# A change to a kernel

A Trainium2 kernel in Tile for eight cores. Each change is traced through the code before it is run; then its result is given, and at the end why.

## The inputs

From the reference program:

~~~python
kernel_name = 'mk_decoder_postln_d1_seqx_r8_0bb897'
~~~

The reference program's inputs, by name, type and shape, before any split over the cores:

~~~text
x: bfloat16 [8, 256, 128]
ctx_1024: bfloat16 [8, 1601, 128]
L0_attn_Wq: bfloat16 [128, 128]
L0_attn_Wk: bfloat16 [128, 128]
L0_attn_Wv: bfloat16 [128, 128]
L0_attn_Wp: bfloat16 [128, 128]
L0_attn_pos_emb_k: bfloat16 [256, 8]
L0_xattn_Wq: bfloat16 [128, 128]
L0_xattn_Wk: bfloat16 [128, 128]
L0_xattn_Wv: bfloat16 [128, 128]
L0_xattn_Wo: bfloat16 [128, 128]
L0_ffn_Wr: bfloat16 [128, 8]
L0_ffn_W1: bfloat16 [8, 128, 512]
L0_ffn_W2: bfloat16 [8, 512, 128]
~~~

## The kernel

This version passes the check below.

~~~python
from concourse import mybir
import concourse.bass as bass
from concourse.libnrt import PhysicalAddress, get_dma_mask_from_physical, logical_to_physical_core_id
BF = mybir.dt.bfloat16
F32 = mybir.dt.float32
F16 = mybir.dt.float16
U32 = mybir.dt.uint32
AF = mybir.ActivationFunctionType
OP = mybir.AluOpType
AX = mybir.AxisListType
PSUM = bass.MemoryType.PSUM
END = object()
GROUP = [list(range(8))]
C = 128
NCH = 2
NB = C // 16
NKT = 13
PREP = (1, 1, 1, 1, 1, 0, 1, 1, 1, 0, 1, 0, 0, 0, 0, 0, 1, 1, 0, 0, 2)
NEXT = (0, 0, 0, 0, 0, 0, 0, 0, 0, 0, 1, 0, 1, 0, 1, 1, 1, 1, 2, 1, 0)
EARLY = 3
SC = 1.0 / (8.0 ** 0.5)
_DBG = False
def input_shard_spec():
    s = ("core_a", "core_b", "hbm")
    return {"x": (s, None, None), "ctx_1024": (s, None, None)}
def kernel(tc, ins, outs):
    nc = tc.nc
    with tc.tile_pool(name="cp", bufs=1) as cp, tc.tile_pool(
        name="wp", bufs=2
    ) as wp, tc.tile_pool(
        name="big", bufs=3, space=PSUM
    ) as pbig, tc.tile_pool(name="ms", bufs=1, space=PSUM) as pms, tc.tile_pool(
        name="ac", bufs=1, space=PSUM
    ) as pac:
        with tc.manual_schedule(engines={mybir.EngineType.PE}):
            _body(tc, nc, ins, outs, cp, wp, pbig, pms, pac)
def _body(tc, nc, ins, outs, cp, wp, pbig, pms, pac):
    V, S, G, T = nc.vector, nc.scalar, nc.gpsimd, nc.tensor
    def dump(name, ap):
        if _DBG:
            d = nc.dram_tensor("dbg_" + name, list(ap.shape), ap.dtype)
            nc.sync.dma_start(out=d[:], in_=ap)
    def load(eng, n, src, shape):
        t = cp.tile(shape, BF, name=n)
        eng.dma_start(out=t[:], in_=src)
        return t
    x_tok = load(nc.sync, "x_tok", ins["x"][0].rearrange("(c p) d -> p c d", p=C), [C, NCH, 128])
    wq = load(nc.scalar, "wq", ins["L0_attn_Wq"][:, :], [128, 128])
    wk = load(nc.sync, "wk", ins["L0_attn_Wk"][:, :], [128, 128])
    posn = load(nc.scalar, "posn", ins["L0_attn_pos_emb_k"].rearrange("(t p) d -> p t d", p=128), [128, 2, 8])
    wv = load(nc.sync, "wv", ins["L0_attn_Wv"][:, :], [128, 128])
    ctx = cp.tile([128, NKT, 128], BF, name="ctx")
    cin = ins["ctx_1024"][0]
    nc.sync.dma_start(out=ctx[:, 0:12, :], in_=cin[0:1536, :].rearrange("(p k) d -> p k d", p=128))
    xk = load(nc.scalar, "xk", ins["L0_xattn_Wk"][:, :], [128, 128])
    nc.sync.dma_start(out=ctx[0:65, 12, :], in_=cin[1536:1601, :])
    xv = load(nc.sync, "xv", ins["L0_xattn_Wv"][:, :], [128, 128])
    wr = load(nc.sync, "wr", ins["L0_ffn_Wr"][:, :], [128, 8])
    warm = cp.tile([128, 512], BF, name="warm")
    V.memset(warm[:], 0.0)
    tab = cp.tile([1, 8], F32, name="tab")
    S.activation(tab[:], warm[0:1, 0:8], AF.Exp)
    pwm = pac.tile([128, 512], F32, name="pwm", tag="acc")
    def spin(n):
        for _ in range(n):
            T.matmul(pwm[:], warm[:, 0:128], warm[:], start=True, stop=True)
    idb = cp.tile([128, 128], BF, name="idb")
    idf = cp.tile([128, 128], F32, name="idf")
    idh = cp.tile([128, 128], F16, name="idh")
    G.memset(idf[:], 1.0)
    G.affine_select(out=idf[:], in_=idf[:], pattern=[[-1, 128]], compare_op=OP.is_equal, fill=0.0, base=0, channel_multiplier=1)
    V.tensor_copy(idb[:], idf[:])
    r4 = cp.tile([8, 4, 32], BF, name="r4")
    G.memset(r4[:], 1.0)
    G.affine_select(out=r4[:], in_=r4[:], pattern=[[-8, 4], [1, 32]], compare_op=OP.is_equal, fill=0.0, base=0, channel_multiplier=-1)
    mj = cp.tile([128, 16], F32, name="mj")
    G.memset(mj[:], SC)
    G.affine_select(out=mj[:], in_=mj[:], pattern=[[8, 16]], compare_op=OP.is_ge, fill=0.0, base=-120, channel_multiplier=1)
    G.affine_select(out=mj[:], in_=mj[:], pattern=[[-8, 16]], compare_op=OP.is_ge, fill=0.0, base=127, channel_multiplier=-1)
    m16 = cp.tile([128, 16], F32, name="m16")
    G.memset(m16[:], 1.0)
    G.affine_select(out=m16[:], in_=m16[:], pattern=[[-8, 16]], compare_op=OP.is_ge, fill=0.0, base=0, channel_multiplier=1)
    G.affine_select(out=m16[:], in_=m16[:], pattern=[[8, 16]], compare_op=OP.is_ge, fill=0.0, base=7, channel_multiplier=-1)
    mh = cp.tile([128, 8, 16], BF, name="mh")
    V.tensor_tensor(out=mh[:], in0=m16[:, 0:8].unsqueeze(2).broadcast_to([128, 8, 16]), in1=m16[:, 8:16].unsqueeze(2).broadcast_to([128, 8, 16]), op=OP.add)
    WqS = cp.tile([128, 4, 4, 8, 4], BF, name="WqS")
    xq = load(nc.gpsimd, "xq", ins["L0_xattn_Wq"][:, :], [128, 128])
    wp_ = load(nc.gpsimd, "wp_", ins["L0_attn_Wp"][:, :], [128, 128])
    xo = load(nc.gpsimd, "xo", ins["L0_xattn_Wo"][:, :], [128, 128])
    G.memset(WqS[:], 0.0)
    vs = cp.tile([128, 2, 16, 17], BF, name="vs")
    G.memset(vs[:, :, :, 16:17], 1.0)
    v2 = cp.tile([128, NKT, 16, 9], BF, name="v2")
    G.memset(v2[:, :, :, 8:9], 1.0)
    epsc = cp.tile([C, 1], F32, name="epsc")
    G.memset(epsc[:], -0.5)
    spin(4)
    xT = cp.tile([128, 256], BF, name="xT")
    px = pms.tile([128, 256], BF, name="px", tag="ms")
    for c in range(NCH):
        T.transpose(px[:, c * C:(c + 1) * C], x_tok[:, c, :], idb[:])
    V.tensor_copy(xT[:], px[:])
    pw = pbig.tile([128, 3, 128], BF, name="pw", tag="big")
    T.transpose(pw[:, 0, :], wq[:], idb[:])
    WqT = cp.tile([128, 128], BF, name="WqT")
    V.tensor_copy(WqT[:], pw[:, 0, :])
    wqR = cp.tile([128, 16, 16, 8], BF, name="wqR")
    for g in range(2):
        V.tensor_copy(wqR[:, g * 8:g * 8 + 8], WqT[:, g * 64:g * 64 + 64].rearrange("p (h d) -> p h d", d=8).unsqueeze(2).broadcast_to([128, 8, 16, 8]))
    eT = cp.tile([8, 512], BF, name="eT")
    ptx = cp.tile([128, 496], BF, name="ptx")
    kh = cp.tile([128, 256], BF, name="kh")
    kl = cp.tile([128, 256], BF, name="kl")
    WkT = cp.tile([128, 128], BF, name="WkT")
    WvT = cp.tile([128, 128], BF, name="WvT")
    V.tensor_copy(idh[:], idf[:])
    def prefix():
        T.transpose(pw[:, 1, :], wk[:], idb[:])
        S.copy(WkT[:], pw[:, 1, :])
        pet = pac.tile([8, 256], BF, name="pet", tag="acc")
        for t in range(2):
            T.transpose(pet[:, t * 128:(t + 1) * 128], posn[:, t, :], idb[:])
        for o, n, i0 in ((127, 128, 128), (255, 128, 0), (0, 127, -128), (383, 128, -127)):
            src = pet[:, i0:i0 + n] if i0 >= 0 else pet[:, -i0:1 - i0].broadcast_to([8, n])
            S.activation(eT[:, o:o + n], src, AF.Copy, scale=2.0)
        pk = pms.tile([128, 256], F32, name="pk", tag="ms")
        T.matmul(pk[:], WkT[:], xT[:], start=True, stop=True)
        S.copy(kh[:], pk[:])
        V.tensor_tensor(out=kl[:], in0=pk[:], in1=kh[:], op=OP.subtract)
        yield
        pp = pac.tile([128, 496], F32, name="pp", tag="acc")
        for k in range(4):
            for g in range(4):
                jr = 4 * g + k
                T.matmul(pp[32 * g:32 * g + 32, :], r4[:, k, :], eT[:, jr:jr + 496], start=(k == 0), stop=(k == 3), skip_group_check=True, tile_position=(0, 32 * g))
        S.copy(ptx[:], pp[:])
        yield
    def late_consts():
        negm = cp.tile([128, 1], F32, name="negm")
        V.tensor_reduce(out=negm[:], in_=idf[:, 1:128:4], axis=AX.X, op=OP.add, negate=True)
        tri = cp.tile([C, C], BF, name="tri")
        G.memset(tri[:], 1.0)
        G.affine_select(out=tri[:], in_=tri[:], pattern=[[1, C]], compare_op=OP.is_ge, fill=0.0, base=0, channel_multiplier=-1)
        ones = cp.tile([C, C], BF, name="ones")
        G.memset(ones[:], 1.0)
        iot = cp.tile([C, 8], F32, name="iot")
        G.iota(iot[:], pattern=[[1, 8]], base=0, channel_multiplier=0, allow_small_or_imprecise_dtypes=True)
        rlt = cp.tile([8, 8, 8], F32, name="rlt")
        G.memset(rlt[:], 1.0)
        G.affine_select(out=rlt[:], in_=rlt[:], pattern=[[1, 8], [-1, 8]], compare_op=OP.is_gt, fill=0.0, base=0, channel_multiplier=0)
        pid = G.partition_id()
        before = cp.tile([8, 8], F32, name="before")
        G.tensor_copy(before[:], rlt[:].rearrange("a p r -> a (p r)")[:, bass.ds(pid * 8, 8)])
        return negm, tri, ones, iot, before
    negm, tri, ones, iot, before = late_consts()
    WF = cp.tile([128, 2, 128], F32, name="WF")
    wrF = cp.tile([128, 8], F32, name="wrF")
    ctxT = cp.tile([128, NKT * 128], BF, name="ctxT")
    NK = 1536 + 65
    kS = cp.tile([128, 4, NK], BF, name="kS")
    onek = cp.tile([32, NK], BF, name="onek")
    G.memset(onek[:], 1.0)
    kT = [cp.tile([128, 1024], BF, name="kTa"), cp.tile([128, NK - 1024], BF, name="kTb")]
    XkT = cp.tile([128, 128], BF, name="XkT")
    XvT = cp.tile([128, 128], BF, name="XvT")
    XqT = cp.tile([128, 128], BF, name="XqT")
    km = cp.tile([128, 7], F32, name="km")
    w12 = []
    def prep():
        pw = pac.tile([128, 6, 128], BF, name="pw2", tag="acc")
        T.transpose(pw[:, 0, :], xk[:], idb[:])
        T.transpose(pw[:, 1, :], xv[:], idb[:])
        T.transpose(pw[:, 5, :], wv[:], idb[:])
        S.copy(XkT[:], pw[:, 0, :])
        pc = pbig.tile([128, 1024], BF, name="pc", tag="big")
        for kt in range(8):
            T.transpose(pc[:, kt * 128:kt * 128 + 128], ctx[:, kt, :], idb[:])
        S.copy(ctxT[:, 0:1024], pc[:])
        yield
        pc = pms.tile([128, NK - 1024], BF, name="pc1", tag="ms")
        for kt in range(8, NKT):
            m = 128 if kt < 12 else 65
            T.transpose(pc[:, (kt % 8) * 128:(kt % 8) * 128 + m], ctx[0:m, kt, :], idb[0:m, 0:m])
        S.copy(ctxT[:, 1024:NK], pc[:])
        S.copy(XvT[:], pw[:, 1, :])
        S.copy(WvT[:], pw[:, 5, :])
        yield
        for half in range(2):
            o, n = (0, 1024) if half == 0 else (1024, NK - 1024)
            pq = pbig.tile([128, 1024], F32, name="pq", tag="big")
            for a in range(0, n, 512):
                b = min(n, a + 512)
                T.matmul(pq[:, a:b], XkT[:], ctxT[:, o + a:o + b], start=True, stop=True)
            S.copy(kT[half][:], pq[:, 0:n])
            for c in range(4):
                for t in range(2):
                    (nc.sync if t else nc.gpsimd).dma_start(out=kS[t:128:4, c, o:o + n], in_=kT[half][32 * c:32 * c + 32, :])
            yield
        for t in range(2, 4):
            nc.sync.dma_start(out=kS[t:128:4, :, :], in_=onek[:].unsqueeze(1).broadcast_to([32, 4, NK]))
        w12.append(load(nc.sync, "w1", ins["L0_ffn_W1"].rearrange("e d f -> d e f"), [128, 8, 512]))
        w12.append(load(nc.sync, "w2", ins["L0_ffn_W2"].rearrange("e (t f) d -> f e t d", f=128), [128, 8, 4, 128]))
        pv = pms.tile([128, 2, 128], F32, name="pv", tag="ms")
        for t in range(2):
            T.matmul(pv[:, t, :], xT[:, t * 128:(t + 1) * 128], WvT[:], start=True, stop=True)
        pvr = pv[:].rearrange("p t (h d) -> p t h d", d=8)
        S.copy(vs[:, :, :, 0:8], pvr)
        V.tensor_tensor(out=vs[:, :, :, 8:16], in0=pvr, in1=vs[:, :, :, 0:8], op=OP.subtract)
        yield
        T.transpose(pw[:, 2, :], xq[:], idb[:])
        T.transpose(pw[:, 3, :], wp_[:], idb[:])
        T.transpose(pw[:, 4, :], xo[:], idb[:])
        for u in range(2):
            S.copy(WqS[:, :, :, :, u], pw[:, 2, :].rearrange("p (c r d) -> p c r d", c=4, d=8))
        S.copy(XqT[:], pw[:, 2, :])
        S.copy(WF[:], pw[:, 3:5, :])
        G.tensor_copy(wrF[:], wr[:])
        yield
        for k0 in range(0, NKT, 4):
            nk = min(4, NKT - k0)
            m = 128 if nk == 4 else 65
            pq = pbig.tile([128, 4, 128], F32, name="pqv", tag="big")
            for k in range(nk):
                T.matmul(pq[0:m, k, :], ctxT[:, (k0 + k) * 128:(k0 + k) * 128 + m], XvT[:], start=True, stop=True)
            if k0 == 4:
                for j, part in enumerate([kT[0][:, 256 * a:256 * a + 256] for a in range(4)] + [kT[1][:, 0:289], kT[1][:, 289:577], km[:, 0:6]]):
                    V.tensor_reduce(out=km[:, j:j + 1], in_=part, axis=AX.X, op=OP.max, apply_absolute_value=True)
            S.copy(v2[0:m, k0:k0 + nk, :, 0:8], pq[0:m, 0:nk, :].rearrange("p k (h d) -> p k h d", d=8))
            yield
    unsafe = [cp.tile([1, 1], mybir.dt.int32, name=f"unsafe_{i}") for i in range(NCH)]
    accs = [None] * NCH
    crossing = []
    x1 = [cp.tile([C, 128], F32, name=f"x1_{i}") for i in range(NCH)]
    qS = [cp.tile([128, 4, C], BF, name=f"qS_{i}") for i in range(NCH)]
    x2 = [cp.tile([C, 128], F32, name=f"x2_{i}") for i in range(NCH)]
    oh = cp.tile([C, NCH, 8], BF, name="oh")
    ohf = cp.tile([C, NCH, 8], F32, name="ohf")
    x22 = [cp.tile([C, 128], F32, name=f"x22_{i}") for i in range(NCH)]
    ohT = cp.tile([8, NCH, C], F32, name="ohT")
    lim = cp.tile([C, NCH], F32, name="lim")
    fo = [cp.tile([C, 128], F32, name=f"fo_{i}") for i in range(NCH)]
    call = cp.tile([8, 8, 1], F32, name="call")
    land = cp.tile([C, NCH, 8, 128], BF, name="land")
    mine = [cp.tile([C, 128], BF, name=f"mine_{i}") for i in range(NCH)]
    G.memset(land[:], 0.0)
    def layernorm(dst, src):
        st = wp.tile([C, 6], F32, name="bnst")
        mv = wp.tile([C, 2], F32, name="bnmv")
        rs = wp.tile([C, 1], F32, name="bnrs")
        V.bn_stats(out=st[:], in_=src)
        V.bn_aggr(out=mv[:], in_=st[:])
        V.tensor_scalar(out=rs[:], in0=mv[:, 1:2], scalar1=1e-5, scalar2=None, op0=OP.add)
        G.tensor_tensor(out=rs[:], in0=rs[:], in1=epsc[:], op=OP.pow)
        V.tensor_scalar(out=dst, in0=src, scalar1=mv[:, 0:1], scalar2=rs[:], op0=OP.subtract, op1=OP.mult)
    def attn_out(pa, k, res, dst, sp=0):
        rd = wp.tile([C, 16], F32, name=f"rd{k}")
        V.reciprocal(out=rd[:], in_=pa[:, :, 8 if k else 16])
        rb = rd[:].unsqueeze(2).broadcast_to([C, 16, 8])
        y = wp.tile([C, 16, 8], F32, name=f"y{k}")
        if k == 0:
            V.tensor_reduce(out=y[:], in_=pa[:, :, 0:16].rearrange("p h (u d) -> p h d u", u=2), axis=AX.X, op=OP.add)
            V.tensor_tensor(out=y[:], in0=y[:], in1=rb, op=OP.mult)
        else:
            V.tensor_tensor(out=y[:], in0=pa[:, :, 0:8], in1=rb, op=OP.mult)
        hot(2 * sp)
        yield
        pyt = pms.tile([128, C], F32, name="pyt", tag="ms")
        T.transpose(pyt[:], y[:].rearrange("p h d -> p (h d)"), idf[:])
        yT = wp.tile([128, C], F32, name=f"yT{k}")
        V.tensor_copy(yT[:], pyt[:])
        hot(sp)
        yield
        pr = pms.tile([C, 128], F32, name="pr", tag="ms")
        T.matmul(pr[:], yT[:], WF[:, k, :], start=True, stop=True)
        hot(6 * sp)
        xr = wp.tile([C, 128], F32, name=f"xr{k}")
        V.tensor_tensor(out=xr[:], in0=pr[:], in1=res, op=OP.add)
        layernorm(dst, xr[:])
    def self_chunk(i):
        cs = slice(i * C, (i + 1) * C)
        HB = NB // 2
        qb = [wp.tile([128, HB, 16, 16], F16, name=f"qb{z}") for z in range(2)]
        qm = [wp.tile([128, 2, HB, 8, 16], BF, name=f"qm{z}") for z in range(2)]
        pq = pms.tile([128, C], F32, name="pqs", tag="ms")
        T.matmul(pq[:], WqT[:], xT[:, cs], start=True, stop=True)
        qh = wp.tile([128, C], BF, name="qh")
        ql = wp.tile([128, C], BF, name="ql")
        V.tensor_scalar(out=qh[:], in0=pq[:], scalar1=SC, scalar2=None, op0=OP.mult)
        V.scalar_tensor_tensor(out=ql[:], in0=pq[:], scalar=SC, in1=qh[:], op0=OP.mult, op1=OP.subtract)
        def mask_q(z):
            for u, q in enumerate((qh, ql)):
                (G if i else V).tensor_tensor(
                    out=qm[z][:, u],
                    in0=q[:, z * 64:z * 64 + 64].rearrange("p (b j) -> p b j", j=16).unsqueeze(2).broadcast_to([128, HB, 8, 16]),
                    in1=mh[:].unsqueeze(1).broadcast_to([128, HB, 8, 16]),
                    op=OP.mult,
                )
        def mask_qb(z, h0, n, src):
            V.tensor_tensor(
                out=qb[z][:, :, h0:h0 + n, :].rearrange("p b h j -> p h b j"),
                in0=src[:, :, z * 64:z * 64 + 64].rearrange("p h (b j) -> p h b j", j=16),
                in1=mj[:].unsqueeze(1).unsqueeze(1).broadcast_to([128, n, HB, 16]),
                op=OP.mult,
            )
        mask_q(0)
        yield
        for g in range(2):
            pqb = pbig.tile([128, 8, C], F32, name="pqb", tag="big")
            for h in range(8):
                T.matmul(pqb[:, h, :], wqR[:, g * 8 + h].rearrange("p j d -> p (j d)"), xT[:, cs], start=True, stop=True)
            for z in range(2):
                mask_qb(z, g * 8, 8, pqb)
            yield
        mask_q(1)
        et = wp.tile([128, 2, 16, C], F16, name="et")
        def flip(u, e):
            pt = (pms if (i == 0 and u < 3) or crossing else pbig).tile([128, 2, 2, 2, 128], F16, name="pt", tag="ms" if (i == 0 and u < 3) or crossing else "big")
            for t in range(2):
                for b2 in range(2):
                    for hh in range(2):
                        T.transpose(pt[:, t, b2, hh, :], e[:, hh, b2, t * 128:(t + 1) * 128], idh[:])
            ev = et[:].rearrange("p t h (b j) -> p t b h j", j=16)
            for t in range(2):
                V.tensor_copy(ev[:, t, u * 2:u * 2 + 2], pt[:, t].rearrange("p b g (h j) -> p b (g h) j", j=16))
        prev = None
        for u in range(NB // 2):
            pbt = pbig.tile([128, 2, 2, 256], F32, name="pb0", tag="big")
            pb = [pbt[:, 0], pbt[:, 1]]
            for b2 in range(2):
                b = u * 2 + b2
                s0 = i * C + b * 16
                for hh in range(2):
                    T.matmul(pb[hh][:, b2, :], qb[b // HB][:, b % HB, hh * 8:hh * 8 + 8, :].rearrange("p h j -> p (h j)"), ptx[:, 240 - s0:496 - s0], start=(b2 == 0), stop=False, skip_group_check=True)
            yield
            for b2 in range(2):
                b = u * 2 + b2
                for k, (qi, kk) in enumerate(((0, kh), (1, kh), (0, kl))):
                    for hh in range(2):
                        p = slice(hh * 64, hh * 64 + 64)
                        T.matmul(pb[hh][:, b2, :], qm[b // HB][p, qi, b % HB].rearrange("p h j -> p (h j)"), kk[p, :], start=False, stop=(k == 2), skip_group_check=True)
            e = wp.tile([128, 2, 2, 256], F16, name="e")
            mx = [wp.tile([128, 2], F32, name=f"mx{hh}") for hh in range(2)]
            for hh in range(2):
                V.tensor_reduce(out=mx[hh][:], in_=pb[hh], axis=AX.X, op=OP.max, negate=True)
            for hh in range(2):
                for b2 in range(2):
                    S.activation(e[:, hh, b2, :], pb[hh][:, b2, :], AF.Exp, bias=mx[hh][:, b2:b2 + 1])
            yield
            if prev is not None:
                flip(*prev)
                yield
            prev = (u, e)
        flip(*prev)
        yield
        if crossing:
            yield
        pa = pms.tile([C, 16, 17], F32, name="pa", tag="ms")
        for h in range(16):
            for t in range(2):
                T.matmul(pa[:, h, :], et[:, t, h, :], vs[:, t, h, :], start=(t == 0 and h == 0), stop=(t == 1), skip_group_check=True)
        yield
        for _ in attn_out(pa, 0, x_tok[:, i, :], x1[i][:]):
            yield
            if crossing:
                yield
        yield
        if crossing:
            yield
        px1 = pms.tile([128, C], F32, name="px1", tag="ms")
        T.transpose(px1[:], x1[i][:], idf[0:C, 0:C])
        x1T = wp.tile([128, 2, C], BF, name="x1T")
        V.tensor_copy(x1T[:, 0], px1[:])
        V.tensor_tensor(out=x1T[:, 1], in0=px1[:], in1=x1T[:, 0], op=OP.subtract)
        yield
        if crossing:
            yield
        pqp = (pms if i else pac).tile([128, C], F32, name="pqp", tag="ms" if i else "acc")
        T.matmul(pqp[:], XqT[:], x1T[:, 0], start=True, stop=True)
        qk = wp.tile([128, 1], F32, name="qk")
        V.tensor_reduce(out=qk[:], in_=pqp[:], axis=AX.X, op=OP.max, apply_absolute_value=True)
        V.tensor_tensor(out=qk[:], in0=qk[:], in1=km[:, 6:7], op=OP.mult)
        if crossing:
            yield
            yield
        def bound():
            pb = (pms if i else pac).tile([1, 16], F32, name="pbd", tag="ms" if i else "acc")
            T.matmul(pb[:], qk[:], m16[:], start=True, stop=True)
            bm = wp.tile([1, 1], F32, name="bm")
            V.tensor_reduce(out=bm[:], in_=pb[:], axis=AX.X, op=OP.max)
            V.tensor_scalar(out=unsafe[i][:], in0=bm[:], scalar1=60.0 / SC, scalar2=None, op0=OP.is_gt)
        if i:
            bound()
            yield
        pq2 = pms.tile([128, 4, C], F32, name="pq2", tag="ms")
        for c in range(4):
            for u in range(2):
                T.matmul(pq2[:, c, :], WqS[:, c].rearrange("p r d t -> p (r d t)"), x1T[:, u], start=(u == 0), stop=(u == 1))
            if c == 2 and i == 0:
                bound()
        q2h = wp.tile([128, 4, C], BF, name="q2h")
        V.tensor_copy(q2h[:], pq2[:])
        V.scalar_tensor_tensor(out=qS[i][:], in0=q2h[:], scalar=negm[:], in1=pq2[:], op0=OP.mult, op1=OP.add)
        yield
    def guard(i):
        val = nc.values_load(unsafe[i][0:1, 0:1], engines=(mybir.EngineType.PE, mybir.EngineType.DVE), min_val=0, max_val=1)
        with tc.If(val > 0, preferred_fallthrough_block=False):
            mxs = wp.tile([C, 16, 4], F32, name="mxs")
            for c in range(4):
                for r in range(4):
                    for j in range(4):
                        n = min(512, NK - 512 * j)
                        p = pms.tile([C, 512], F32, name="pmx", tag="ms")
                        T.matmul(p[:, 0:n], qS[i][32 * r:32 * r + 32, c, :], kS[32 * r:32 * r + 32, c, 512 * j:512 * j + n], start=True, stop=True)
                        V.tensor_reduce(out=mxs[:, 4 * c + r, j:j + 1], in_=p[:, 0:n], axis=AX.X, op=OP.max)
            Mx = wp.tile([C, 16, 32], F32, name="Mx")
            V.memset(Mx[:], 0.0)
            V.tensor_reduce(out=Mx[:, :, 2], in_=mxs[:], axis=AX.X, op=OP.max, negate=True)
            pm = pms.tile([128, 4, C], F32, name="pmt", tag="ms")
            for c in range(4):
                T.transpose(pm[:, c, :], Mx[:, 4 * c:4 * c + 4, :].rearrange("p r i -> p (r i)"), idf[:])
            V.tensor_tensor(out=qS[i][:], in0=qS[i][:], in1=pm[:], op=OP.add)
    def cross():
        def av(i, kt, es):
            if kt == 0:
                accs[i] = pac.tile([C, 16, 9], F32, name="pa2", tag="acc")
            pa = accs[i]
            m = 128 if kt < 12 else 65
            for r in range(4):
                for c in range(4):
                    h = 4 * c + r
                    T.matmul(pa[:, h, :], es[r // 2][0:m, r % 2, c, :], v2[0:m, kt, h, :], start=(kt == 0 and r == 0 and c == 0), stop=(kt == NKT - 1), skip_group_check=True)
        prev = None
        for i in range(NCH):
            guard(i)
            for kt in range(NKT):
                m = 128 if kt < 12 else 65
                pbs = [pbig.tile([128, 2, 4, C], F32, name="pbx", tag="big") for _ in range(2)]
                for c in range(4):
                    for r in range(4):
                        T.matmul(pbs[r // 2][0:m, r % 2, c, :], kS[32 * r:32 * r + 32, c, kt * 128:kt * 128 + m], qS[i][32 * r:32 * r + 32, c, :],
                                 start=True, stop=True, skip_group_check=True)
                es = []
                for rp in range(2):
                    e = wp.tile([128, 2, 4, C], BF, name="ex", bufs=5)
                    S.activation(e[0:m], pbs[rp][0:m], AF.Exp, scale=SC)
                    es.append(e)
                yield
                if prev is not None:
                    av(*prev)
                    if prev[1] == NKT - 1:
                        yield prev[0]
                prev = (i, kt, es)
                yield
        av(*prev)
    def post_chunk(i, sp=0):
        yield from attn_out(accs[i], 1, x1[i][:], x2[i][:], sp)
        dump(f"x2_{i}", x2[i][:])
        yield
        px2 = pms.tile([128, C], F32, name="px2", tag="ms")
        T.transpose(px2[:], x2[i][:], idf[:])
        x2T = wp.tile([128, C], F32, name="x2T")
        x2b = wp.tile([128, C], BF, name="x2b")
        V.tensor_copy(x2b[:], px2[:])
        V.tensor_copy(x2T[:], px2[:])
        G.tensor_scalar(out=x22[i][:], in0=x2[i][:], scalar1=2.0, scalar2=None, op0=OP.mult)
        hot(sp)
        yield
        pl = pms.tile([C, 8], F32, name="pl", tag="ms")
        T.matmul(pl[:], x2T[:], wrF[:], start=True, stop=True)
        m8 = wp.tile([C, 8], F32, name="m8")
        ix = wp.tile([C, 8], U32, name="ix")
        V.max(out=m8[:], in_=pl[:])
        V.max_index(out=ix[:], in_max=m8[:], in_values=pl[:])
        ixf = wp.tile([C, 1], F32, name="ixf")
        V.tensor_copy(ixf[:], ix[:, 0:1])
        V.tensor_scalar(out=oh[:, i], in0=iot[:], scalar1=ixf[:], scalar2=None, op0=OP.is_equal)
        nm = wp.tile([C, 1], F32, name="nm")
        V.tensor_scalar(out=nm[:], in0=m8[:, 0:1], scalar1=-1.0, scalar2=None, op0=OP.mult)
        ee = wp.tile([C, 8], F32, name="ee")
        S.activation(ee[:], pl[:], AF.Exp, bias=nm[:])
        sm = wp.tile([C, 1], F32, name="sm")
        V.tensor_reduce(out=sm[:], in_=ee[:], axis=AX.X, op=OP.add)
        V.reciprocal(out=sm[:], in_=sm[:])
        V.tensor_copy(ohf[:, i], oh[:, i])
        ohp = wp.tile([C, 8], F32, name="ohp")
        V.tensor_scalar(out=ohp[:], in0=oh[:, i], scalar1=sm[:], scalar2=None, op0=OP.mult)
        yield
        yield x2b, ohp
    def positions(i):
        ppp = pms.tile([C, 8], F32, name="ppp", tag="ms")
        T.matmul(ppp[:], tri[:], oh[:, i], start=True, stop=(i == 0))
        for j in range(i):
            T.matmul(ppp[:], ones[:], oh[:, j], start=False, stop=(j == i - 1))
        ps = wp.tile([C, 8], F32, name="ps")
        V.tensor_tensor(out=ps[:], in0=ppp[:], in1=ohf[:, i], op=OP.mult)
        V.tensor_reduce(out=lim[:, i:i + 1], in_=ps[:], axis=AX.X, op=OP.add)
        V.tensor_scalar(out=lim[:, i:i + 1], in0=lim[:, i:i + 1], scalar1=-1.0, scalar2=320.5, op0=OP.mult, op1=OP.add)
        poT = (pms if i == 0 else pbig).tile([8, C], F32, name="poT", tag="ms" if i == 0 else "big")
        T.transpose(poT[:], ohf[:, i], idf[:])
        V.tensor_copy(ohT[:, i], poT[:])
    def ffn1(ph, e, x2b):
        for f in range(4):
            T.matmul(ph[:, f, :], w12[0][:, e, f * 128:(f + 1) * 128], x2b[:], start=True, stop=True)
    def ffn2(po, e, hs):
        for f in range(4):
            T.matmul(po[:], hs[:, f, :], w12[1][:, e, f, :], start=(f == 0), stop=(f == 3))
    def relu(eng, hs, ph):
        if eng is S:
            S.activation(hs[:], ph[:], AF.Relu)
        else:
            V.tensor_scalar(out=hs[:], in0=ph[:], scalar1=0.0, scalar2=None, op0=OP.max)
    def axpy(dst, po, scalar, add, minus=False):
        V.scalar_tensor_tensor(out=dst, in0=po, scalar=scalar, in1=add, op0=OP.mult, op1=OP.subtract if minus else OP.add)
    late = []
    def early_post(i):
        for r in post_chunk(i):
            if r is None:
                yield
                yield
        x2b, ohp = r
        late.append(r)
        yield
        positions(i)
        yield
        for e in range(EARLY):
            ph = pms.tile([128, 4, C], F32, name="ph", tag="ms")
            ffn1(ph, e, x2b)
            hs = wp.tile([128, 4, C], BF, name="hs")
            relu(V, hs, ph)
            yield
            yield
            po = pms.tile([C, 128], F32, name="po", tag="ms")
            ffn2(po, e, hs)
            axpy(fo[i][:], po[:], ohp[:, e:e + 1], fo[i][:] if e else x2[i][:], e == 0)
            yield
            yield
    def filler(i):
        x2b, ohp = late[0]
        q = []
        def f2():
            e, hs = q.pop(0)
            po = pbig.tile([C, 128], F32, name="pof", tag="big")
            ffn2(po, e, hs)
            tmp = wp.tile([C, 128], F32, name="tmp")
            S.activation(tmp[:], po[:], AF.Copy, scale=ohp[:, e:e + 1])
            G.tensor_tensor(out=fo[i][:], in0=fo[i][:], in1=tmp[:], op=OP.add)
        for e in range(EARLY, 8):
            ph = pbig.tile([128, 4, C], F32, name="phf", tag="big")
            ffn1(ph, e, x2b)
            hs = wp.tile([128, 4, C], BF, name="hsf", bufs=4)
            relu(S, hs, ph)
            q.append((e, hs))
            yield
            if len(q) == 3:
                f2()
                yield
        while q:
            f2()
            yield
    fill = []
    def hot(n):
        for _ in range(n):
            next(fill[0], None)
    def chain(*gens):
        for g in gens:
            yield from g
    def drain(g):
        for _ in g:
            pass
    side = chain(prefix(), prep())
    selfs = chain(*[self_chunk(i) for i in range(1, NCH)])
    for n, _ in enumerate(self_chunk(0)):
        for g, plan in ((side, PREP), (selfs, NEXT)):
            for _ in range(plan[n] if n < len(plan) else 0):
                next(g, None)
    drain(side)
    crossing.append(True)
    others = [selfs]
    for tag in cross():
        if tag is not None:
            others.append(early_post(tag))
        for g in others:
            next(g, None)
    for g in others:
        drain(g)
    out = outs[0]
    psp = nc.sync.partition_id()
    with tc.collective(replica_groups=GROUP, shared_outs=[call[:], land[:]], sems=1 + NCH) as cc:
        keep = [None, None]
        def counts():
            pcn = pac.tile([8, 1], F32, name="pcn", tag="acc")
            for i in range(NCH):
                T.matmul(pcn[:], oh[:, i], ones[:, 0:1], start=(i == 0), stop=(i == NCH - 1))
            cnt = cp.tile([8, 1], F32, name="cnt")
            V.tensor_copy(cnt[:], pcn[:])
            inc = cc.remote_dma_broadcast_einops(call[:], cnt[:], remote_sem=cc.sems[0], repeat="R p f -> S p R f")
            cc.wait_inc(cc.sems[0], inc, acquire=[call[:]])
            cm = cp.tile([8, 8], F32, name="cm")
            V.tensor_tensor(out=cm[:], in0=call[:].rearrange("p r f -> p (r f)"), in1=before[:], op=OP.mult)
            base = cp.tile([8, 1], F32, name="base")
            V.tensor_reduce(out=base[:], in_=cm[:], axis=AX.X, op=OP.add)
            return base
        def kept(base):
            pbs = pbig.tile([C, NCH], F32, name="pbs", tag="big")
            for i in range(NCH):
                T.matmul(pbs[:, i:i + 1], ohT[:, i], base[:], start=True, stop=True)
            kp = cp.tile([C, NCH], F32, name="kp")
            V.tensor_tensor(out=kp[:], in0=pbs[:], in1=lim[:], op=OP.is_lt)
            return kp
        def finish(i):
            layernorm(mine[i][:], fo[i][:])
            for arm in tc.SwitchCoreId([mybir.EngineType.Pool]):
                rank = arm.logical % 8
                node0 = arm.logical - rank
                dst = [logical_to_physical_core_id(node0 + r) for r in range(8)]
                if rank == 0:
                    total = 0
                    for r in range(1, 8):
                        total += bin(get_dma_mask_from_physical(dst[r], dst[0])).count("1")
                    cc.wait_inc(cc.sems[1 + i], total, acquire=[land[:, i]])
                else:
                    pa = PhysicalAddress.from_phys(dst[0], node_id=arm.node_id_4)
                    cc.remote_dma(land[:, i, rank, :], mine[i][:], remote_sem=cc.sems[1 + i], pid=pa.pnc, routing_id=pa.rid,
                                  dma_engine_mask=get_dma_mask_from_physical(arm.pa.phys, dst[0]))
            with tc.If(psp == 0):
                nc.sync.dma_start(out=out[0, i * C:(i + 1) * C, :], in_=mine[i][:])
                nc.sync.dma_start(out=out[1:8, i * C:(i + 1) * C, :].rearrange("r p d -> p r d"), in_=land[:, i, 1:8, :])
        last = NCH - 1
        fill.append(filler(0))
        for r in post_chunk(last, True):
            pass
        drain(fill[0])
        x2b, ohp = r
        q = []
        base = None
        def f2():
            e, hs = q.pop(0)
            po = (pbig if e > 5 else pac if e % 2 else pms).tile([C, 128], F32, name="pot", tag="big" if e > 5 else "acc" if e % 2 else "ms")
            ffn2(po, e, hs)
            axpy(fo[last][:], po[:], ohp[:, e:e + 1], fo[last][:] if e else x2[last][:], e == 0)
        for e in range(10):
            if e < 8:
                ph = pbig.tile([128, 4, C], F32, name="pht", tag="big")
                ffn1(ph, e, x2b)
                hs = wp.tile([128, 4, C], BF, name="hst", bufs=4)
                relu(S, hs, ph)
                q.append((e, hs))
            if e > 1:
                f2()
            if e == 1:
                base = counts()
            if e == 3:
                positions(last)
            if e == 8:
                kp = kept(base)
                axpy(fo[0][:], fo[0][:], kp[:, 0:1], x22[0][:])
                finish(0)
        axpy(fo[last][:], fo[last][:], kp[:, last:NCH], x22[last][:])
        finish(last)
~~~

## The check

Each version is built for the chip and then run in the instruction-level simulator with its race detector on. The run must end, and the outputs must be finite and agree with the reference within bounds. A version can fail by a data race, a semaphore race, a deadlock, NaN or inf, wrong values, a read of memory that it has not written, or a refusal by the build. The simulator fills memory that was never written with NaN and refuses most reads of bytes that still belong to an earlier tile. Tile gives a tile its slot at its first write; tiles of one tag take their slots in the order in which the code first writes them, while other ready work may be reordered; a deadlock over slots is found when the kernel is built. The race detector takes semaphore waits and drains, with what follows from them, as order. Queue order serves between TensorE's matmuls and transposes, except in the row-tile case below; on another engine it does not order a compute instruction's write after an earlier compute instruction's read, whatever the distance. It also counts as data races, when nothing orders them, two engines on one PSUM bank and 32-partition quadrant, reads included; two matmuls from different row tiles of one tiling mode into one bank and quadrant; and two Pool instructions in which different Q7 cores both read or both write the same 16 partitions, the cores being counted from each operand's start partition. A wait on an engine's compute instruction covers its earlier compute instructions. Most reads of SBUF or PSUM bytes last written under another tensor's name are refused, padding included.

## Change 1, to the kernel above

~~~diff
--- before.py
+++ after.py
@@ -1,3 +1,4 @@
+import struct
 from concourse import mybir
 import concourse.bass as bass
 from concourse.libnrt import PhysicalAddress, get_dma_mask_from_physical, logical_to_physical_core_id
@@ -15,10 +16,11 @@
 NCH = 2
 NB = C // 16
 NKT = 13
-PREP = (1, 1, 1, 1, 1, 0, 1, 1, 1, 0, 1, 0, 0, 0, 0, 0, 1, 1, 0, 0, 2)
-NEXT = (0, 0, 0, 0, 0, 0, 0, 0, 0, 0, 1, 0, 1, 0, 1, 1, 1, 1, 2, 1, 0)
+PREP = (1, 0, 1, 1, 0, 1, 1, 0, 0, 1, 0, 0, 1, 0, 1, 0, 1, 0, 0, 0, 2)
+NEXT = (0, 0, 0, 0, 0, 0, 1, 0, 0, 1, 0, 1, 0, 0, 1, 1, 1, 1, 2, 1, 0)
 EARLY = 3
 SC = 1.0 / (8.0 ** 0.5)
+BOUND_BITS = struct.unpack("<i", struct.pack("<f", 60.0 / SC))[0]
 _DBG = False
 def input_shard_spec():
     s = ("core_a", "core_b", "hbm")
@@ -107,6 +109,11 @@
     wqR = cp.tile([128, 16, 16, 8], BF, name="wqR")
     for g in range(2):
         V.tensor_copy(wqR[:, g * 8:g * 8 + 8], WqT[:, g * 64:g * 64 + 64].rearrange("p (h d) -> p h d", d=8).unsqueeze(2).broadcast_to([128, 8, 16, 8]))
+    mj1 = cp.tile([128, 16], F16, name="mj1")
+    pqs = pms.tile([128, 256], F32, name="pqs", tag="ms")
+    T.matmul(pqs[:], WqT[:], xT[:], start=True, stop=True)
+    qh = cp.tile([128, 256], BF, name="qh")
+    ql = cp.tile([128, 256], BF, name="ql")
     eT = cp.tile([8, 512], BF, name="eT")
     ptx = cp.tile([128, 496], BF, name="ptx")
     kh = cp.tile([128, 256], BF, name="kh")
@@ -123,17 +130,14 @@
         for o, n, i0 in ((127, 128, 128), (255, 128, 0), (0, 127, -128), (383, 128, -127)):
             src = pet[:, i0:i0 + n] if i0 >= 0 else pet[:, -i0:1 - i0].broadcast_to([8, n])
             S.activation(eT[:, o:o + n], src, AF.Copy, scale=2.0)
+        etd = nc.dram_tensor("etd", [8, 512], BF)
+        nc.scalar.dma_start(out=etd[:, 0:511], in_=eT[:, 0:511])
+        nc.scalar.dma_start(out=ptx[:], in_=bass.AP(etd, 0, [[1, 16], [512, 8], [1, 496]]))
+        spin(1)
         pk = pms.tile([128, 256], F32, name="pk", tag="ms")
         T.matmul(pk[:], WkT[:], xT[:], start=True, stop=True)
         S.copy(kh[:], pk[:])
         V.tensor_tensor(out=kl[:], in0=pk[:], in1=kh[:], op=OP.subtract)
-        yield
-        pp = pac.tile([128, 496], F32, name="pp", tag="acc")
-        for k in range(4):
-            for g in range(4):
-                jr = 4 * g + k
-                T.matmul(pp[32 * g:32 * g + 32, :], r4[:, k, :], eT[:, jr:jr + 496], start=(k == 0), stop=(k == 3), skip_group_check=True, tile_position=(0, 32 * g))
-        S.copy(ptx[:], pp[:])
         yield
     def late_consts():
         negm = cp.tile([128, 1], F32, name="negm")
@@ -200,7 +204,7 @@
             nc.sync.dma_start(out=kS[t:128:4, :, :], in_=onek[:].unsqueeze(1).broadcast_to([32, 4, NK]))
         w12.append(load(nc.sync, "w1", ins["L0_ffn_W1"].rearrange("e d f -> d e f"), [128, 8, 512]))
         w12.append(load(nc.sync, "w2", ins["L0_ffn_W2"].rearrange("e (t f) d -> f e t d", f=128), [128, 8, 4, 128]))
-        pv = pms.tile([128, 2, 128], F32, name="pv", tag="ms")
+        pv = pbig.tile([128, 2, 128], F32, name="pv", tag="big")
         for t in range(2):
             T.matmul(pv[:, t, :], xT[:, t * 128:(t + 1) * 128], WvT[:], start=True, stop=True)
         pvr = pv[:].rearrange("p t (h d) -> p t h d", d=8)
@@ -227,7 +231,7 @@
                     V.tensor_reduce(out=km[:, j:j + 1], in_=part, axis=AX.X, op=OP.max, apply_absolute_value=True)
             S.copy(v2[0:m, k0:k0 + nk, :, 0:8], pq[0:m, 0:nk, :].rearrange("p k (h d) -> p k h d", d=8))
             yield
-    unsafe = [cp.tile([1, 1], mybir.dt.int32, name=f"unsafe_{i}") for i in range(NCH)]
+    unsafe = [cp.tile([1, 1], F32, name=f"unsafe_{i}") for i in range(NCH)]
     accs = [None] * NCH
     crossing = []
     x1 = [cp.tile([C, 128], F32, name=f"x1_{i}") for i in range(NCH)]
@@ -281,25 +285,22 @@
         HB = NB // 2
         qb = [wp.tile([128, HB, 16, 16], F16, name=f"qb{z}") for z in range(2)]
         qm = [wp.tile([128, 2, HB, 8, 16], BF, name=f"qm{z}") for z in range(2)]
-        pq = pms.tile([128, C], F32, name="pqs", tag="ms")
-        T.matmul(pq[:], WqT[:], xT[:, cs], start=True, stop=True)
-        qh = wp.tile([128, C], BF, name="qh")
-        ql = wp.tile([128, C], BF, name="ql")
-        V.tensor_scalar(out=qh[:], in0=pq[:], scalar1=SC, scalar2=None, op0=OP.mult)
-        V.scalar_tensor_tensor(out=ql[:], in0=pq[:], scalar=SC, in1=qh[:], op0=OP.mult, op1=OP.subtract)
+        if i == 0:
+            V.tensor_scalar(out=qh[:], in0=pqs[:], scalar1=SC, scalar2=None, op0=OP.mult)
+            V.scalar_tensor_tensor(out=ql[:], in0=pqs[:], scalar=SC, in1=qh[:], op0=OP.mult, op1=OP.subtract)
         def mask_q(z):
             for u, q in enumerate((qh, ql)):
                 (G if i else V).tensor_tensor(
                     out=qm[z][:, u],
-                    in0=q[:, z * 64:z * 64 + 64].rearrange("p (b j) -> p b j", j=16).unsqueeze(2).broadcast_to([128, HB, 8, 16]),
+                    in0=q[:, i * C + z * 64:i * C + z * 64 + 64].rearrange("p (b j) -> p b j", j=16).unsqueeze(2).broadcast_to([128, HB, 8, 16]),
                     in1=mh[:].unsqueeze(1).broadcast_to([128, HB, 8, 16]),
                     op=OP.mult,
                 )
         def mask_qb(z, h0, n, src):
-            V.tensor_tensor(
+            (G if i else V).tensor_tensor(
                 out=qb[z][:, :, h0:h0 + n, :].rearrange("p b h j -> p h b j"),
                 in0=src[:, :, z * 64:z * 64 + 64].rearrange("p h (b j) -> p h b j", j=16),
-                in1=mj[:].unsqueeze(1).unsqueeze(1).broadcast_to([128, n, HB, 16]),
+                in1=(mj1 if i else mj)[:].unsqueeze(1).unsqueeze(1).broadcast_to([128, n, HB, 16]),
                 op=OP.mult,
             )
         mask_q(0)
@@ -308,10 +309,16 @@
             pqb = pbig.tile([128, 8, C], F32, name="pqb", tag="big")
             for h in range(8):
                 T.matmul(pqb[:, h, :], wqR[:, g * 8 + h].rearrange("p j d -> p (j d)"), xT[:, cs], start=True, stop=True)
+            if i:
+                qbs = wp.tile([128, 8, C], F16, name="qbs")
+                S.activation(qbs[:], pqb[:], AF.Copy, scale=SC)
+                pqb = qbs
             for z in range(2):
                 mask_qb(z, g * 8, 8, pqb)
             yield
         mask_q(1)
+        if i == 0:
+            V.tensor_scalar(out=mj1[:], in0=mj[:], scalar1=0.0, scalar2=None, op0=OP.is_gt)
         et = wp.tile([128, 2, 16, C], F16, name="et")
         def flip(u, e):
             pt = (pms if (i == 0 and u < 3) or crossing else pbig).tile([128, 2, 2, 2, 128], F16, name="pt", tag="ms" if (i == 0 and u < 3) or crossing else "big")
@@ -326,18 +333,22 @@
         for u in range(NB // 2):
             pbt = pbig.tile([128, 2, 2, 256], F32, name="pb0", tag="big")
             pb = [pbt[:, 0], pbt[:, 1]]
-            for b2 in range(2):
-                b = u * 2 + b2
-                s0 = i * C + b * 16
-                for hh in range(2):
-                    T.matmul(pb[hh][:, b2, :], qb[b // HB][:, b % HB, hh * 8:hh * 8 + 8, :].rearrange("p h j -> p (h j)"), ptx[:, 240 - s0:496 - s0], start=(b2 == 0), stop=False, skip_group_check=True)
-            yield
-            for b2 in range(2):
-                b = u * 2 + b2
-                for k, (qi, kk) in enumerate(((0, kh), (1, kh), (0, kl))):
+            def content():
+                for b2 in range(2):
+                    b = u * 2 + b2
+                    for k, (qi, kk) in enumerate(((0, kh), (1, kh), (0, kl))):
+                        for hh in range(2):
+                            p = slice(hh * 64, hh * 64 + 64)
+                            T.matmul(pb[hh][:, b2, :], qm[b // HB][p, qi, b % HB].rearrange("p h j -> p (h j)"), kk[p, :], start=(u == 0 and b2 == 0 and k == 0), stop=(u > 0 and k == 2), skip_group_check=True)
+            def pos():
+                for b2 in range(2):
+                    b = u * 2 + b2
+                    s0 = i * C + b * 16
                     for hh in range(2):
-                        p = slice(hh * 64, hh * 64 + 64)
-                        T.matmul(pb[hh][:, b2, :], qm[b // HB][p, qi, b % HB].rearrange("p h j -> p (h j)"), kk[p, :], start=False, stop=(k == 2), skip_group_check=True)
+                        T.matmul(pb[hh][:, b2, :], qb[b // HB][:, b % HB, hh * 8:hh * 8 + 8, :].rearrange("p h j -> p (h j)"), ptx[:, 240 - s0:496 - s0], start=(u > 0 and b2 == 0), stop=(u == 0), skip_group_check=True)
+            (pos if u else content)()
+            yield
+            (content if u else pos)()
             e = wp.tile([128, 2, 2, 256], F16, name="e")
             mx = [wp.tile([128, 2], F32, name=f"mx{hh}") for hh in range(2)]
             for hh in range(2):
@@ -385,9 +396,7 @@
         def bound():
             pb = (pms if i else pac).tile([1, 16], F32, name="pbd", tag="ms" if i else "acc")
             T.matmul(pb[:], qk[:], m16[:], start=True, stop=True)
-            bm = wp.tile([1, 1], F32, name="bm")
-            V.tensor_reduce(out=bm[:], in_=pb[:], axis=AX.X, op=OP.max)
-            V.tensor_scalar(out=unsafe[i][:], in0=bm[:], scalar1=60.0 / SC, scalar2=None, op0=OP.is_gt)
+            V.tensor_reduce(out=unsafe[i][:], in_=pb[:], axis=AX.X, op=OP.max)
         if i:
             bound()
             yield
@@ -402,8 +411,8 @@
         V.scalar_tensor_tensor(out=qS[i][:], in0=q2h[:], scalar=negm[:], in1=pq2[:], op0=OP.mult, op1=OP.add)
         yield
     def guard(i):
-        val = nc.values_load(unsafe[i][0:1, 0:1], engines=(mybir.EngineType.PE, mybir.EngineType.DVE), min_val=0, max_val=1)
-        with tc.If(val > 0, preferred_fallthrough_block=False):
+        val = nc.values_load(unsafe[i][0:1, 0:1].bitcast(mybir.dt.int32), engines=(mybir.EngineType.PE, mybir.EngineType.DVE), min_val=0, max_val=0x7FFFFFFF)
+        with tc.If(val > BOUND_BITS, preferred_fallthrough_block=False):
             mxs = wp.tile([C, 16, 4], F32, name="mxs")
             for c in range(4):
                 for r in range(4):
~~~

### Trace

1. The diff, in order:
 - `struct` and `BOUND_BITS`: the int32 pattern of 60.0/SC. `PREP` and `NEXT` get new interleaving counts.
 - `mj1` [128,16] F16; `pqs` [128,256] F32 in `pms` tag "ms"; `qh`/`ql` move to `cp` at width 256.
 - `prefix`: `eT` goes out to DRAM `etd` and back into `ptx` by two scalar-queue DMAs; `spin(1)` is added; the `pp` matmuls (tag "acc"), their copy and one yield are removed.
 - `pv` moves from `pms` "ms" to `pbig` "big". `unsafe` becomes F32.
 - `self_chunk`: shared q projection; for i=1 `qbs` by ScalarE and `mask_qb` on Pool; `mj1` written in chunk 0.
 - `content`/`pos`: order and start/stop flags swap at u=0.
 - `bound` keeps the raw maximum; `guard` compares its bits.

2. Schedule counts. `prefix` now has 1 yield and `prep` 10 (2 context, 2 halves, pv, xq, 4 v2), so 11. The new `PREP` sums to 11, at n = 0, 2, 3, 5, 6, 9, 12, 14, 16, and twice at 20. Chunk 0 yields n=0 after `mask_q(0)`, 1 and 2 after the `pqb` groups, 3 and 4 for u=0, 5-7, 8-10, 11-13, flip at 14, `pa` at 15, `attn_out` at 16 and 17, then 18, 19, 20. `km` is written in the k0=4 step at n=16 and read after n=19. `vs` is written at n=9, before `pa`. The counts meet the reads.

3. `mj1`: written after `mask_q(1)` of chunk 0, before n=3. Chunk 1 first advances at n=6, so the writer precedes `mask_qb` of i=1. `qh`/`ql` are written over all 256 columns at i=0, before `mask_q(0)`.

4. `pqs` in "ms": `px`, then `pqs`, then `pk`. The last readers of `pqs` are the two VectorE operations at the start of `self_chunk(0)`, which is run to its first yield before `side` is first advanced. Neither waits for `pk`, so that slot passes on.

5. `etd` contents. `eT` is written at 0..126, 127..254, 255..382 and 383..510, which is all of 0:511. The read reaches column 15+495 = 510, row 7: inside what was written. Partition 8j+d receives eT[d, j+n]. Formerly `r4` put d at row 8k+d of group g with jr = 4g+k, so partition 8·jr+d held the same values. Layout agrees. The Trainium skill says two DMAs through one engine are not ordered, so the readback needs the first DMA's semaphore. Whether the builder tracks a plain DRAM tensor is not shown in the printed lines; this stays a possible race, not a certain one.

6. `spin(1)`. Which tile does it write? `T.matmul(pwm[:], warm[:, 0:128], warm[:], start=True, stop=True)`, where `pwm = pac.tile([128, 512], F32, name="pwm", tag="acc")`. The pool `pac` has `bufs=1`, so tag "acc" has exactly one slot.
 First writes in "acc" order: `spin(4)` gives the slot to `pwm`; then in `prefix` `pet = pac.tile([8, 256], BF, name="pet", tag="acc")` first writes through `T.transpose(pet[:, t * 128:(t + 1) * 128], posn[:, t, :], idb[:])`. Only after these, and after the four `S.activation` reads and the DMAs, comes `spin(1)`.

7. Could `pet` get its slot first? The slot is freed when `pwm` is released, and a release depends on all accessors of the tile. Before the change the accessors were the four matmuls of `spin(4)`, all ahead of `pet`. Now a fifth accessor follows `pet`. TensorE is under `tc.manual_schedule(engines={mybir.EngineType.PE})`, so the new matmul cannot be moved ahead of the `pet` transposes. The transpose waits for the release of `pwm`, the release waits for the matmul, and the matmul stands behind the transpose in TensorE's order. A cycle with one slot, independent of timing.

8. Could a second slot or another tag break it? `pwm` is a single Python object closed over by `spin`, not re-created per call, so no fresh tile is made. No other "acc" buffer exists. `prefix` is run on the first `next(side)` at n=0 and always contains the call. Nothing closes the cycle.

9. Remaining places. PSUM legality on Pool: for i=1 `pqb = qbs` puts the operand in SBUF, so Pool does not touch PSUM. SC is applied by the ScalarE copy and `mj1` is a 0/1 mask, so the product keeps its scale.

10. Flags at u=0: `content` starts at b2=0, k=0 for each hh; pb[hh] is 2·256·4 = 2048 bytes, one bank each. b2=1 with start False finds cleared bits and overwrites. The hh=0 and hh=1 row tiles write separate banks. `pos` then accumulates with stop. For u>0 the flags are as before. `kh` comes from `prefix` at n=0, ahead of u=0. Sound.

11. `guard`: the maximum is of absolute products, so non-negative; for such floats the bit order equals numeric order, and `val > BOUND_BITS` repeats the old test. `pv` in "big" has its readers directly after it, on ScalarE and VectorE, so its slot is freed without a circle.

12. Weighing: the DRAM round trip is a possible fault. The reuse of `pwm` after `pet` in a one-slot tag is certain on every schedule and is met while slots are assigned at build. The forecast is a deadlock over the "acc" slot.

Verdict before the run: it deadlocks (chance of passing: 4 in 100).

### Result

The version deadlocked.

~~~text
concourse.bass_interp.DeadlockException: Deadlock detected!
Tile pet_255 (needed by I-256, InstMatmult from kernel.py::129) is waiting for a slot of tag 'acc' of pool 'ac' (bufs=1); all of that tag's slots are held by pwm_134.
If the tiles on a line above must be live at the same time, raise bufs= for their tag or give some of them another tag.
Core 0, ins I-257, InstMatmult from kernel.py::129 deadlocked waiting for instruction I-256, InstMatmult from kernel.py::129 to start in instruction I-257
Core 0, ins I-258, InstActivation from kernel.py::132 deadlocked waiting for instruction I-256, InstMatmult from kernel.py::129 to complete in instruction I-258
Core 0, ins I-258, InstActivation from kernel.py::132 deadlocked waiting for instruction I-257, InstMatmult from kernel.py::129 to complete in instruction I-258
Core 0, ins I-259, InstActivation from kernel.py::132 deadlocked waiting for instruction I-258, InstActivation from kernel.py::132 to start in instruction I-259
Core 0, ins I-260, InstActivation from kernel.py::132 deadlocked waiting for instruction I-258, InstActivation from kernel.py::132 to start in instruction I-260
Core 0, ins I-261, InstActivation from kernel.py::132 deadlocked waiting for instruction I-259, InstActivat
~~~

## Trying a fix

Steps 6 to 8 of the trace found this: pet_255 is their pet, I-256 its first transpose, and pwm_134 the pwm holding the single slot of 'acc' in pool 'ac'. A repair must give spin(1) its own tile; allocating inside spin keeps the added matmul.

~~~diff
--- before.py
+++ after.py
@@ -63,6 +63,6 @@
     tab = cp.tile([1, 8], F32, name="tab")
     S.activation(tab[:], warm[0:1, 0:8], AF.Exp)
-    pwm = pac.tile([128, 512], F32, name="pwm", tag="acc")
     def spin(n):
+        pwm = pac.tile([128, 512], F32, name="pwm", tag="acc")
         for _ in range(n):
             T.matmul(pwm[:], warm[:, 0:128], warm[:], start=True, stop=True)
~~~

The four matmuls of spin(4) now end the first pwm, then pet follows, then a second pwm, then pw2. Each can release the slot without waiting for its successor, since no TensorE access of an earlier tile comes later and the four activations that read `pet` depend on nothing behind its transposes. The PSUM total is unchanged. The deadlock may have hidden a race in the etd round trip, whose write and readback need a semaphore between them, or a slip in the bit comparison of guard. Both weigh less than the expectation of a pass. Chance of passing: 77 in 100.

The patched version passed the check.

The run confirms that a `pwm` made on each call of `spin` cures the deadlock, and that no other fault meets the check; the patched version was not run on a chip. `spin(1)` stays in `prefix`. What is given up is an overlap: its matmul, and the `pk` matmul behind it in TensorE's order, now wait for the four activations that read `pet`. The try's "must" is too strong: a `spin(1)` called ahead of the first transpose into `pet` could keep the shared `pwm`, since no access of it would then stand behind `pet` in TensorE's order.

## Why change 1 failed

The rule that decides has two parts. A tile takes its slot at its first write, as the check states; it gives the slot up only after its last accessor, which is how Tile releases a tile. A later access through an enclosing name therefore lengthens the old tile's hold. Before change 1, `spin(4)` was the only call, and all its matmuls stood ahead of `pet` in TensorE's fixed order.

On a chip. The build stops while the instructions are being ordered, so no program exists and nothing reaches a chip.

The trace in hindsight. Steps 6 and 7 decided it and hold: the late `spin(1)` reuses `pwm`, tag "acc" has one slot, and TensorE's order is fixed. Step 8 has a slip: its "Nothing closes the cycle" has to read that nothing breaks it, since step 7 has just shown the cycle closed. Step 5's doubt, the `etd` readback possibly racing with its write, stands in lines that the patched version keeps, and that version passed; this settles it for the check, though neither the step nor the run shows how the DRAM tensor is tracked.

To carry over. When a call to a helper that writes an enclosing tile is added later in a kernel, list the tiles of that tag first written in between: with `bufs=1` and a fixed TensorE order, a TensorE access of the old tile behind a TensorE first write of the new one closes a cycle.
